# Start-up activation-table warm-up on the Scalar engine: its source, destination and semaphore threshold, in a hex-grid convolution kernel with group norm

A Trainium2 kernel in raw Bass, reviewed for correctness before it was run.

## The reference

~~~python
import numpy as np
import jax
import jax.numpy as jnp
def _softmax(x, axis=-1):
    return jax.nn.softmax(x, axis=axis)
def _gelu(x):
    return jax.nn.gelu(x, approximate=True)
def _silu(x):
    return jax.nn.silu(x)
def _sigmoid(x):
    return jax.nn.sigmoid(x)
def _layernorm(x, axis=-1, eps=1e-5):
    m = jnp.mean(x, axis=axis, keepdims=True)
    v = jnp.var(x, axis=axis, keepdims=True)
    return (x - m) / jnp.sqrt(v + eps)
def _scatter_add(tgt, idx, src, axis=0):
    return tgt.at[idx].add(src)
def _segment_sum(src, seg, n):
    return jax.ops.segment_sum(src, seg, n)
kernel_name = 'mk_conv_preact_d1_conv_nchw64_01a86f'
def setup_inputs(seed: int = 0):
    np.random.seed(seed)
    _w = jnp.asarray
    def _rec_inputs():
        import jax
        import jax.numpy as jnp
        _gk = jax.random.key(seed)
        x = -0.000125 + 0.9999 * jax.random.normal(jax.random.fold_in(_gk, 1), (2048, 64, 16, 16), jnp.float32)
        return x
    x = _rec_inputs()
    def _L0_conv_setup():
        import jax
        import jax.numpy as jnp
        import numpy as np
        DST_R = np.array([1, 1, 2, 3, 4, 4, 6, 7, 8, 10, 11, 12, 14, 14, 15, 16, 17, 17, 16, 15, 14, 14, 12, 10, 8, 6, 4, 4, 3, 2])
        DST_C = np.array([3, 5, 7, 9, 10, 11, 13, 13, 14, 15, 15, 16, 15, 16, 15, 14, 13, 11, 9, 7, 6, 5, 3, 2, 1, 0, 0, 1, 1, 2])
        SRC_R = np.array([13, 13, 14, 15, 16, 16, 6, 7, 8, 10, 11, 12, 2, 2, 3, 4, 5, 5, 4, 3, 2, 2, 12, 10, 8, 6, 16, 16, 15, 14])
        SRC_C = np.array([15, 5, 7, 9, 10, 11, 1, 1, 2, 3, 3, 4, 3, 4, 3, 2, 1, 11, 9, 7, 6, 5, 15, 14, 13, 12, 12, 13, 13, 14])
        _UP = np.zeros((4, 4), np.float32)
        _UP[[0, 0, 1, 2, 2], [0, 1, 1, 1, 2]] = 1
        _LEFT = np.zeros((4, 4), np.float32)
        _LEFT[[1, 2, 2, 2, 3], [1, 0, 1, 2, 1]] = 1
        _RIGHT = np.zeros((4, 4), np.float32)
        _RIGHT[[1, 2, 2, 2, 3], [1, 1, 2, 3, 3]] = 1
        def _out_mask():
            m = np.ones((16, 16), np.float32)
            for i in range(9):
                m[i, 7 + i:16] = 0
            for i in range(7):
                m[9 + i, 0:i + 1] = 0
            m[0, 4:7] = 0
            m[1, 6:8] = 0
            m[2, 8] = 0
            m[3, 9] = 0
            m[6, 12] = 0
            m[7, 13] = 0
            m[8, 14] = 0
            m[9, 14] = 0
            m[10, 14] = 0
            m[11, 15] = 0
            m[13:, 14:] = 0
            m[15, 13] = 0
            m[15, 7:9] = 0
            m[13, 5] = 0
            m[14, 6] = 0
            m[8, 0] = 0
            m[9, 1] = 0
            m[7, 0] = 0
            m[3, 0] = 0
            m[0:3, 0:2] = 0
            m[0, 2] = 0
            return m
        OUT_MASK = _out_mask()
        def _conv(x, w, b):
            y = jax.lax.conv_general_dilated(x, w, window_strides=(2, 2), padding='VALID', dimension_numbers=('NCHW', 'OIHW', 'NCHW'))
            return y + b[None, :, None, None]
        key = jax.random.key(seed)
        ks = jax.random.split(key, 7)
        B, C, O = (2048, 64, 64)
        x = jax.random.normal(ks[0], (B, C, 16, 16), dtype=jnp.float32)
        w_up = jax.random.normal(ks[1], (O, C, 4, 4), dtype=jnp.float32) * 0.05
        b_up = jax.random.normal(ks[2], (O,), dtype=jnp.float32) * 0.05
        w_left = jax.random.normal(ks[3], (O, C, 4, 4), dtype=jnp.float32) * 0.05
        b_left = jax.random.normal(ks[4], (O,), dtype=jnp.float32) * 0.05
        w_right = jax.random.normal(ks[5], (O, C, 4, 4), dtype=jnp.float32) * 0.05
        b_right = jax.random.normal(ks[6], (O,), dtype=jnp.float32) * 0.05
        return {'x': x, 'w_up': w_up, 'b_up': b_up, 'w_left': w_left, 'b_left': b_left, 'w_right': w_right, 'b_right': b_right}
    _L0_conv_all = _L0_conv_setup()
    _L0_conv_in = {k: v for k, v in _L0_conv_all.items() if k in ('w_up', 'b_up', 'w_left', 'b_left', 'w_right', 'b_right', )}
    del _L0_conv_all
    return {
        "x": x,
        "L0_conv_w_up": _L0_conv_in["w_up"],
        "L0_conv_b_up": _L0_conv_in["b_up"],
        "L0_conv_w_left": _L0_conv_in["w_left"],
        "L0_conv_b_left": _L0_conv_in["b_left"],
        "L0_conv_w_right": _L0_conv_in["w_right"],
        "L0_conv_b_right": _L0_conv_in["b_right"],
    }
def reference(x, L0_conv_w_up, L0_conv_b_up, L0_conv_w_left, L0_conv_b_left, L0_conv_w_right, L0_conv_b_right):
    import jax
    import jax.numpy as jnp
    def _L0_conv_ref(x, w_up, b_up, w_left, b_left, w_right, b_right):
        import jax
        import jax.numpy as jnp
        import numpy as np
        DST_R = np.array([1, 1, 2, 3, 4, 4, 6, 7, 8, 10, 11, 12, 14, 14, 15, 16, 17, 17, 16, 15, 14, 14, 12, 10, 8, 6, 4, 4, 3, 2])
        DST_C = np.array([3, 5, 7, 9, 10, 11, 13, 13, 14, 15, 15, 16, 15, 16, 15, 14, 13, 11, 9, 7, 6, 5, 3, 2, 1, 0, 0, 1, 1, 2])
        SRC_R = np.array([13, 13, 14, 15, 16, 16, 6, 7, 8, 10, 11, 12, 2, 2, 3, 4, 5, 5, 4, 3, 2, 2, 12, 10, 8, 6, 16, 16, 15, 14])
        SRC_C = np.array([15, 5, 7, 9, 10, 11, 1, 1, 2, 3, 3, 4, 3, 4, 3, 2, 1, 11, 9, 7, 6, 5, 15, 14, 13, 12, 12, 13, 13, 14])
        _UP = np.zeros((4, 4), np.float32)
        _UP[[0, 0, 1, 2, 2], [0, 1, 1, 1, 2]] = 1
        _LEFT = np.zeros((4, 4), np.float32)
        _LEFT[[1, 2, 2, 2, 3], [1, 0, 1, 2, 1]] = 1
        _RIGHT = np.zeros((4, 4), np.float32)
        _RIGHT[[1, 2, 2, 2, 3], [1, 1, 2, 3, 3]] = 1
        def _out_mask():
            m = np.ones((16, 16), np.float32)
            for i in range(9):
                m[i, 7 + i:16] = 0
            for i in range(7):
                m[9 + i, 0:i + 1] = 0
            m[0, 4:7] = 0
            m[1, 6:8] = 0
            m[2, 8] = 0
            m[3, 9] = 0
            m[6, 12] = 0
            m[7, 13] = 0
            m[8, 14] = 0
            m[9, 14] = 0
            m[10, 14] = 0
            m[11, 15] = 0
            m[13:, 14:] = 0
            m[15, 13] = 0
            m[15, 7:9] = 0
            m[13, 5] = 0
            m[14, 6] = 0
            m[8, 0] = 0
            m[9, 1] = 0
            m[7, 0] = 0
            m[3, 0] = 0
            m[0:3, 0:2] = 0
            m[0, 2] = 0
            return m
        OUT_MASK = _out_mask()
        def _conv(x, w, b):
            y = jax.lax.conv_general_dilated(x, w, window_strides=(2, 2), padding='VALID', dimension_numbers=('NCHW', 'OIHW', 'NCHW'))
            return y + b[None, :, None, None]
        xp = jnp.pad(x, ((0, 0), (0, 0), (1, 1), (1, 1)))
        xp = xp.at[:, :, DST_R, DST_C].set(xp[:, :, SRC_R, SRC_C])
        up = _conv(xp, w_up * jnp.asarray(_UP), b_up)
        left = _conv(xp, w_left * jnp.asarray(_LEFT), b_left)
        right = _conv(xp, w_right * jnp.asarray(_RIGHT), b_right)
        B, O = (up.shape[0], up.shape[1])
        out = jnp.zeros((B, O, 16, 16), x.dtype)
        out = out.at[:, :, 0::2, 0::2].set(up)
        out = out.at[:, :, 1::2, 0::2].set(left)
        out = out.at[:, :, 1::2, 1::2].set(right)
        return out * jnp.asarray(OUT_MASK)
    def _gn(v, G=32, eps=1e-5):
        B_, C_, H_, W_ = v.shape
        g = v.reshape(B_, G, C_ // G, H_, W_)
        m = jnp.mean(g, axis=(2, 3, 4), keepdims=True)
        s = jnp.var(g, axis=(2, 3, 4), keepdims=True)
        return ((g - m) / jnp.sqrt(s + eps)).reshape(v.shape)
    def _ln_c(v, eps=1e-6):
        m = jnp.mean(v, axis=1, keepdims=True)
        s = jnp.var(v, axis=1, keepdims=True)
        return (v - m) / jnp.sqrt(s + eps)
    def _ln_t(v, eps=1e-5):
        m = jnp.mean(v, axis=-1, keepdims=True)
        s = jnp.var(v, axis=-1, keepdims=True)
        return (v - m) / jnp.sqrt(s + eps)
    def _to_tokens(v):
        B_, C_, H_, W_ = v.shape
        return v.reshape(B_, C_, H_ * W_).transpose(0, 2, 1)
    def _from_tokens(t, like):
        B_, C_, H_, W_ = like.shape
        return t.transpose(0, 2, 1).reshape(B_, C_, H_, W_)
    x = x + _L0_conv_ref(_gn(x), L0_conv_w_up, L0_conv_b_up, L0_conv_w_left, L0_conv_b_left, L0_conv_w_right, L0_conv_b_right)
    return x
_drawn_inputs = setup_inputs
def setup_inputs(seed=0):
    import zlib
    import numpy as np
    out = dict(_drawn_inputs(seed))
    spreads = {}
    factors = {'L0_conv_b_up': 3.672, 'L0_conv_b_left': 3.646, 'L0_conv_b_right': 3.064}
    for name, (base, spread) in spreads.items():
        noise = np.random.default_rng([zlib.crc32(name.encode()), seed]).standard_normal(out[name].shape)
        drawn = base * np.exp(spread * noise) if base else spread * noise
        out[name] = jnp.asarray(drawn.astype(out[name].dtype))
    for name, factor in factors.items():
        out[name] = (out[name] * factor).astype(out[name].dtype)
    return out
~~~

## The kernel before

This version failed with a data race:

~~~text
RaceCondition: Single-core race (core 0)
WRITE(ident) without proper synchronization with prior op READ(ident) which is Activation instruction #1, but this WRITE is only synchronized with Activation instructions through #0.
Prior Instruction I-2065 : ACT Activation wait:S[cleared]>=1 out=[dt.float32@std_set:[[16, 128], [1, 1]]] in=[dt.float16@ident_set:[[128, 128], [1, 1]], 0, 1, 0] func=ActivationFunctionType.Sqrt 
Current Instruction I-2857 :  PL TensorScalarAffineSelect out=[dt.float16@ident_set:[[128, 128], [1, 128]]] in=[R[Pool_val_1065353216_2858], dt.float16@ident_set:[[128, 128], [1, 128]]] base=0 pattern=[[-1, 128]] channel_multiplier=1 compare_op=AluOpType.not_equal fill_value=nan  update:S[cleared]++1
~~~

~~~python
from contextlib import ExitStack
import concourse.bass as bass
import numpy as np
from concourse import mybir
F32 = mybir.dt.float32
F16 = mybir.dt.float16
I32 = mybir.dt.int32
ALU = mybir.AluOpType
ACT = mybir.ActivationFunctionType
AX = mybir.AxisListType
P = 128
B, C, HW = 2048, 64, 16
PIX = HW * HW
G = 16
NCHUNK = B // (2 * G)
SLOTS = 8
ROUNDS = NCHUNK // SLOTS
LAG = 2
GD = 7
GD0 = 10
EPS = 1e-5
GROUP = 2 * PIX
X_SCALE = 2048.0
W_SCALE = 512.0
TP = 18
T_PAIR = 17 * TP
H_PAIR = 8 * 27 + 9
def t_at(r, c):
    return TP * (r - 1) + c
def h_at(r, c):
    return 27 * (r // 2) - 18 + c if r % 2 == 0 else 27 * (r // 2) + (c - 1) // 2
UP, LEFT, RIGHT = range(3)
TAPS = [
    [(0, 0), (0, 1), (1, 1), (2, 1), (2, 2)],
    [(1, 1), (2, 0), (2, 1), (2, 2), (3, 1)],
    [(1, 1), (2, 1), (2, 2), (2, 3), (3, 3)],
]
OUT_AT = [(0, 0), (1, 0), (1, 1)]
NT = 5
NTAP = 3 * NT
NPART = 2 * NTAP
BANKS = [
    [(UP, 2, 0, 3, 2, 1, 6, (6,)), (UP, 3, 0, 2, 2, 1, 6, (6,))],
    [(LEFT, 2, 0, 2, 2, 1, 6, (6,)), (LEFT, 3, 1, 2, 2, 1, 6, (6,)), (LEFT, 1, 1, 2, 5, 2, 4, (4,))],
    [(RIGHT, 2, 0, 2, 2, 1, 7, (6, 7)), (RIGHT, 3, 0, 2, 2, 1, 6, (6,)), (RIGHT, 0, 1, 2, 7, 3, 2, (2,))],
    [(UP, 1, 1, 2, 6, 3, 3, (3,)), (LEFT, 0, 1, 2, 7, 4, 2, (2,)), (RIGHT, 1, 0, 2, 5, 3, 4, (4,))],
]
NB = len(BANKS)
BANK_COLS = [sum(r[3] * r[6] for r in rects) * G for rects in BANKS]
BANK_AT = [sum(BANK_COLS[:j]) for j in range(NB)]
PIECES = [
    (4, -1, 6, 2, 1, 14), (3, -1, 4, 4, 2, 8), (5, 1, 3, 4, 2, 7),
    (2, 2, 2, 14, 7, 6), (1, 3, 2, 16, 8, 2), (10, 16, 1, 2, 1, 1),
]
DVE_PIECES = 3
ZERO_CELLS = [(6, 14, 2), (10, 17, 1)]
QUARTER = G // 4
WRAPS = [
    (t_at(1, 3), t_at(13, 15), [(13 * TP + 13, -11 * TP - 11, 2), (TP - 1, TP - 1, 4)]),
    (t_at(1, 5), t_at(13, 5), [(13 * TP, -11 * TP, 2), (TP + 2, TP + 2, 4)]),
    (t_at(6, 0), t_at(6, 12), [(13, -11, 2), (2 * TP + 1, 2 * TP + 1, 4)]),
    (t_at(4, 1), t_at(16, 13), [(10 * TP + 5, -14 * TP - 7, 2), (9, -3, 2)]),
    (t_at(7, 13), t_at(7, 1), [(4 * TP + 2, 4 * TP + 2, 2)]),
]
PREP_BANKS = 8
STAT_OPS = 11
def starts(k):
    return isinstance(k, int) and k == 0
def view(tensor, at, dims, first=0, parts=P):
    full = tensor[:, ]
    row = full.ap[0][0]
    return bass.AP(full.tensor, full.offset + first * row + at, [[row, parts]] + [list(d) for d in dims])
def hex_conv(nc, x, w_up, b_up, w_left, b_left, w_right, b_right, out):
    ctx = ExitStack()
    with ctx:
        def sb(name, shape, dt):
            return ctx.enter_context(nc.sbuf_tensor(name, shape, dt))
        def sem(name):
            return ctx.enter_context(nc.semaphore(name))
        x_dram = x.rearrange("(n g h) c r q -> n (h c) g (r q)", g=G, h=2)
        out_dram = out.rearrange("(n g h) c r q -> n (h c) g (r q)", g=G, h=2)
        xs = sb("xs", [P, SLOTS, G * PIX], F32)
        tn = [sb(f"tn{b}", [P, G * T_PAIR], F32) for b in range(2)]
        hi = [sb(f"hi{b}", [P, G * H_PAIR], F16) for b in range(2)]
        lo = [sb(f"lo{b}", [P, G * H_PAIR], F16) for b in range(2)]
        wts = sb("wts", [P, NPART, P], F16)
        res = sb("res", [P, sum(BANK_COLS)], F32)
        ident = sb("ident", [P, P], F16)
        bias = sb("bias", [P, 3], F32)
        stats = sb("stats", [P, 2, G, 12], F32)
        msum = sb("msum", [P, G], F32)
        dev = sb("dev", [P, G, 4], F32)
        vsum = sb("vsum", [P, G], F32)
        var = sb("var", [P, G], F32)
        std = sb("std", [P, G], F32)
        small = sb("small", [P, 4, G], F32)
        rstd = sb("rstd", [P, G], F32)
        nmr = sb("nmr", [P, G], F32)
        wmax = sb("wmax", [P, 6], F32)
        psum = [ctx.enter_context(nc.psum_tensor(f"bank{j}", [P, 512], F32)) for j in range(2 * NB)]
        raw = xs[:, SLOTS - 1, 0:3 * C * 16]
        raw_v = raw.rearrange("p (t c k) -> p t c k", t=3, k=16)
        used = xs[:, SLOTS - 2, 0:NTAP * C]
        used_v = used.rearrange("p (n c) -> p n c", n=NTAP)
        blocks = xs[:, SLOTS - 2, NTAP * C:3 * NTAP * C].bitcast(F16)
        blocks_v = blocks.rearrange("p (n c) -> p n c", n=NPART)
        loaded = [sem(f"loaded{s}") for s in range(SLOTS)]
        stored = [sem(f"stored{s}") for s in range(SLOTS)]
        w_loaded = sem("w_loaded")
        quarter = [sem(f"quarter{n}") for n in range(3)]
        cleared = sem("cleared")
        taps_used = sem("taps_used")
        w_step = sem("w_step")
        w_high = sem("w_high")
        w_low = sem("w_low")
        bn_done = sem("bn_done")
        stat_step = sem("stat_step")
        var_ready = sem("var_ready")
        std_ready = sem("std_ready")
        norm_ready = sem("norm_ready")
        t_dve = sem("t_dve")
        t_act = sem("t_act")
        t_ready = sem("t_ready")
        hi_ready = sem("hi_ready")
        lo_ready = sem("lo_ready")
        lo_small = sem("lo_small")
        bank_full = sem("bank_full")
        bank_empty = sem("bank_empty")
        bank_added = sem("bank_added")
        def t_image(b, g):
            return view(tn[b], g * T_PAIR + t_at(1, 1), [(TP, HW), (1, HW)])
        def wait_t_free(engine, k):
            if starts(k) or starts(k - 1):
                engine.wait_ge(cleared, 2)
            else:
                engine.wait_ge(lo_ready, k - 1)
        def x_image(s, g):
            return xs[:, s, g * PIX:(g + 1) * PIX].rearrange("p (r q) -> p r q", q=HW)
        def t_piece(b, piece):
            r, c, rows, dr, dc, w = piece
            return view(tn[b], t_at(r, c), [(T_PAIR, G), (dr * TP + dc, rows), (1 + r % 2, w)])
        def h_piece(part, piece):
            r, c, rows, dr, dc, w = piece
            step = 27 * (dr // 2) + (dc if r % 2 == 0 else dc // 2)
            return view(part, h_at(r, c), [(H_PAIR, G), (step, rows), (1, w)])
        def unload_weights(engine, copy, j):
            n = min(4, NPART - 4 * j)
            engine.wait_ge(bank_full, j + 1)
            copy(wts[:, 4 * j:4 * j + n, :].rearrange("p n o -> p (n o)"),
                 psum[j][:, 0:n * P]).then_inc(bank_empty, 1)
        block = ctx.enter_context(nc.Block())
        @block.sync
        def _(sp):
            def load(i, s):
                sp.dma_start(xs[:, s, :].rearrange("p (g q) -> p g q", g=G),
                             x_dram[SLOTS * i + s]).then_inc(loaded[s], 16)
            def store(i, s):
                sp.wait_ge(bank_added, NB * (SLOTS * i + s + 1))
                sp.dma_start(out_dram[SLOTS * i + s],
                             xs[:, s, :].rearrange("p (g q) -> p g q", g=G)).then_inc(stored[s], 16)
            for n in range(4):
                pairs = slice(QUARTER * n, QUARTER * (n + 1))
                sp.dma_start(xs[:, 0, :].rearrange("p (g q) -> p g q", g=G)[:, pairs],
                             x_dram[0][:, pairs]).then_inc(quarter[n] if n < 3 else loaded[0], 16)
            for t, w in enumerate((w_up, w_left, w_right)):
                for h in range(2):
                    sp.dma_start(raw[C * h:C * h + C, t * C * 16:(t + 1) * C * 16],
                                 w.rearrange("o c a b -> o (c a b)")).then_inc(w_loaded, 16)
            for t, b in enumerate((b_up, b_left, b_right)):
                for h in range(2):
                    sp.dma_start(bias[C * h:C * h + C, t:t + 1],
                                 b.rearrange("(o a) -> o a", a=1)).then_inc(w_loaded, 16)
            for s in range(1, SLOTS - 2):
                load(0, s)
            sp.wait_ge(bank_empty, PREP_BANKS)
            load(0, SLOTS - 2)
            def step(i, s, more=True):
                store(i, s)
                if s:
                    if more:
                        sp.wait_ge(stored[s - 1], 16 * (i + 1))
                        load(i + 1, s - 1)
                else:
                    if not starts(i):
                        sp.wait_ge(stored[SLOTS - 1], 16 * i)
                    load(i, SLOTS - 1)
            for s in range(SLOTS):
                step(0, s)
            with sp.Fori(1, ROUNDS - 1) as i:
                for s in range(SLOTS):
                    step(i, s)
            for s in range(SLOTS):
                step(ROUNDS - 1, s, more=False)
            for s in range(SLOTS):
                sp.wait_ge(stored[s], 16 * ROUNDS)
        @block.vector
        def _(dve):
            def bn(ahead, g0, g1):
                if ahead is None:
                    return
                i, s = ahead
                if g0 == 0:
                    dve.wait_ge(loaded[s], 16 * (i + 1))
                for g in range(g0, g1):
                    last = nc.vector.bn_stats(stats[:, s % 2, g, 0:6], xs[:, s, g * PIX:(g + 1) * PIX])
                if g1 == G:
                    last.then_inc(bn_done, 1)
            def moments(k, b, ahead=None):
                done = STAT_OPS * k
                means = stats[:, b, :, 1:11:3]
                m2s = stats[:, b, :, 2:12:3]
                nc.vector.stream_shuffle(stats[:, b, :, 6:12], stats[:, b, :, 0:6],
                                         [p ^ 1 for p in range(32)]).then_inc(stat_step, 1)
                bn(ahead, 0, 1)
                dve.wait_ge(stat_step, done + 1)
                nc.vector.reduce_sum(msum[:], means, axis=AX.X).then_inc(stat_step, 1)
                bn(ahead, 1, 2)
                dve.wait_ge(stat_step, done + 2)
                nc.vector.scalar_tensor_tensor(dev[:], msum[:].unsqueeze(2).to_broadcast([P, G, 4]), -0.25, means,
                                               op0=ALU.mult, op1=ALU.add).then_inc(stat_step, 1)
                bn(ahead, 2, 3)
                dve.wait_ge(stat_step, done + 3)
                nc.vector.tensor_tensor(dev[:], dev[:], dev[:], ALU.mult).then_inc(stat_step, 1)
                bn(ahead, 3, 4)
                dve.wait_ge(stat_step, done + 4)
                nc.vector.scalar_tensor_tensor(dev[:], dev[:], float(PIX // 2), m2s,
                                               op0=ALU.mult, op1=ALU.add).then_inc(stat_step, 1)
                bn(ahead, 4, 5)
                dve.wait_ge(stat_step, done + 5)
                nc.vector.reduce_sum(vsum[:], dev[:], axis=AX.X).then_inc(stat_step, 1)
                bn(ahead, 5, 6)
                dve.wait_ge(stat_step, done + 6)
                nc.vector.tensor_scalar(var[:], vsum[:], 1.0 / GROUP, EPS,
                                        ALU.mult, ALU.add).then_inc(var_ready, 1)
                bn(ahead, 6, 7)
            def norms(k, ahead=None):
                done = STAT_OPS * k + 6
                dve.wait_ge(std_ready, k + 1)
                nc.vector.reciprocal(small[:, 0], std[:]).then_inc(stat_step, 1)
                bn(ahead, 7, 8)
                dve.wait_ge(stat_step, done + 1)
                nc.vector.tensor_tensor(small[:, 1], small[:, 0], small[:, 0], ALU.mult).then_inc(stat_step, 1)
                bn(ahead, 8, 9)
                dve.wait_ge(stat_step, done + 2)
                nc.vector.tensor_tensor(small[:, 2], small[:, 1], var[:], ALU.mult).then_inc(stat_step, 1)
                bn(ahead, 9, 10)
                dve.wait_ge(stat_step, done + 3)
                nc.vector.tensor_scalar(small[:, 3], small[:, 2], -0.5 * X_SCALE, 1.5 * X_SCALE,
                                        ALU.mult, ALU.add).then_inc(stat_step, 1)
                dve.wait_ge(stat_step, done + 4)
                nc.vector.tensor_tensor(rstd[:], small[:, 3], small[:, 0], ALU.mult).then_inc(stat_step, 1)
                dve.wait_ge(stat_step, done + 5)
                nc.vector.scalar_tensor_tensor(nmr[:], msum[:], -0.25, rstd[:],
                                               op0=ALU.mult, op1=ALU.mult).then_inc(norm_ready, 1)
            def normalise(k, s, pairs=GD):
                dve.wait_ge(norm_ready, k + 1)
                wait_t_free(dve, k)
                for g in range(pairs):
                    last = nc.vector.tensor_scalar(t_image(s % 2, g), x_image(s, g), rstd[:, g:g + 1], nmr[:, g:g + 1],
                                                   ALU.mult, ALU.add)
                last.then_inc(t_dve, 1)
            def wrap(k, b, more):
                dve.wait_ge(t_dve, k + 1)
                dve.wait_ge(t_act, k + 1)
                for n, (dst, src, dims) in enumerate(WRAPS):
                    if more and n == len(WRAPS) - 1:
                        dve.wait_ge(bn_done, k + 2)
                    last = nc.vector.tensor_copy(view(tn[b], dst, [(T_PAIR, G)] + [(d, n) for d, _, n in dims]),
                                                 view(tn[b], src, [(T_PAIR, G)] + [(d, n) for _, d, n in dims]))
                last.then_inc(t_ready, 1)
            def low_small(k, b):
                dve.wait_ge(hi_ready, k + 1)
                for piece in PIECES[-DVE_PIECES:]:
                    last = nc.vector.tensor_tensor(h_piece(lo[b], piece), t_piece(b, piece),
                                                   h_piece(hi[b], piece), ALU.subtract)
                last.then_inc(lo_small, 1)
            def step(i, s, more=True):
                k = SLOTS * i + s
                ahead = (i, s + 1) if s < SLOTS - 1 else (i + 1, 0)
                if not more:
                    ahead = None
                moments(k, s % 2, ahead)
                norms(k, ahead)
                normalise(k, s)
                low_small(k - 1, (s - 1) % 2)
                bn(ahead, 10, G)
                wrap(k, s % 2, more)
            for n in range(3):
                dve.wait_ge(quarter[n], 16)
                for g in range(QUARTER * n, QUARTER * (n + 1)):
                    nc.vector.bn_stats(stats[:, 0, g, 0:6], xs[:, 0, g * PIX:(g + 1) * PIX])
            dve.wait_ge(loaded[0], 16)
            bn((0, 0), 3 * QUARTER, G)
            dve.wait_ge(bn_done, 1)
            moments(0, 0)
            norms(0)
            normalise(0, 0, GD0)
            dve.wait_ge(taps_used, 1)
            nc.vector.reduce_max(wmax[:, 0:1], used, axis=AX.X, apply_absolute_value=True).then_inc(w_step, 1)
            dve.wait_ge(w_step, 1)
            nc.vector.tensor_scalar(wmax[:, 1:2], wmax[:, 0:1], 1e-30, None, ALU.max).then_inc(w_step, 1)
            dve.wait_ge(w_step, 2)
            nc.vector.tensor_scalar(wmax[:, 2:3].bitcast(I32), wmax[:, 1:2].bitcast(I32), 0x7F800000, None,
                                    ALU.bitwise_and).then_inc(w_step, 1)
            dve.wait_ge(w_step, 3)
            nc.vector.reciprocal(wmax[:, 3:4], wmax[:, 2:3]).then_inc(w_step, 1)
            nc.vector.tensor_scalar(wmax[:, 5:6], wmax[:, 2:3], 1.0 / (W_SCALE * X_SCALE), None,
                                    ALU.mult).then_inc(w_step, 1)
            dve.wait_ge(w_step, 5)
            nc.vector.tensor_scalar(wmax[:, 4:5], wmax[:, 3:4], W_SCALE, None, ALU.mult).then_inc(w_step, 1)
            dve.wait_ge(w_step, 6)
            nc.vector.tensor_scalar(used, used, wmax[:, 4:5], None, ALU.mult).then_inc(w_step, 1)
            wrap(0, 0, False)
            dve.wait_ge(w_step, 7)
            dve.wait_ge(cleared, 1)
            for h in range(2):
                rows = slice(C * h, C * h + C)
                last = nc.vector.tensor_copy(blocks_v[rows, 0:NTAP, rows], used_v[rows])
            last.then_inc(w_high, 1)
            dve.wait_ge(w_high, 1)
            for h in range(2):
                rows = slice(C * h, C * h + C)
                last = nc.vector.tensor_tensor(blocks_v[rows, NTAP:NPART, rows], used_v[rows],
                                               blocks_v[rows, 0:NTAP, rows], ALU.subtract)
            last.then_inc(w_low, 1)
            for j in range(0, PREP_BANKS, 2):
                bn((0, 1), 2 * j, 2 * j + 4)
                unload_weights(dve, nc.vector.tensor_copy, j)
            dve.wait_ge(bn_done, 2)
            for s in range(1, SLOTS):
                step(0, s)
            with dve.Fori(1, ROUNDS - 1) as i:
                for s in range(SLOTS):
                    step(i, s)
            for s in range(SLOTS):
                step(ROUNDS - 1, s, more=s < SLOTS - 1)
            low_small(NCHUNK - 1, (NCHUNK - 1) % 2)
        @block.scalar
        def _(act):
            def root(k):
                act.wait_ge(var_ready, k + 1)
                nc.scalar.activation(std[:], var[:], ACT.Sqrt).then_inc(std_ready, 1)
            def normalise(k, s, g0):
                act.wait_ge(norm_ready, k + 1)
                wait_t_free(act, k)
                for g in range(g0, G):
                    last = nc.scalar.activation(t_image(s % 2, g), x_image(s, g), ACT.Identity,
                                                bias=nmr[:, g:g + 1], scale=rstd[:, g:g + 1])
                last.then_inc(t_act, 1)
            def high(k, b):
                act.wait_ge(t_ready, k + 1)
                act.wait_ge(bank_full, PREP_BANKS + NB * (k - 1))
                for piece in PIECES:
                    last = nc.scalar.copy(h_piece(hi[b], piece), t_piece(b, piece))
                last.then_inc(hi_ready, 1)
            def evacuate(k, b, j):
                act.wait_ge(bank_full, PREP_BANKS + NB * k + j + 1)
                if not starts(k):
                    act.wait_ge(bank_added, NB * (k - 1) + j + 1)
                at = 0
                for n, rect in enumerate(BANKS[j]):
                    cols = rect[3] * rect[6] * G
                    if n and rect[0] == BANKS[j][n - 1][0]:
                        continue
                    cols = sum(q[3] * q[6] * G for q in BANKS[j][n:] if q[0] == rect[0])
                    last = nc.scalar.activation(res[:, BANK_AT[j] + at:BANK_AT[j] + at + cols],
                                                psum[NB * b + j][:, at:at + cols], ACT.Identity,
                                                bias=bias[:, rect[0]:rect[0] + 1], scale=wmax[:, 5:6])
                    at += cols
                last.then_inc(bank_empty, 1)
            def step(i, s, old=True):
                k = SLOTS * i + s
                root(k)
                if old:
                    evacuate(k - LAG, s % 2, 0)
                    evacuate(k - LAG, s % 2, 1)
                normalise(k, s, GD)
                if old:
                    evacuate(k - LAG, s % 2, 2)
                    evacuate(k - LAG, s % 2, 3)
                high(k, s % 2)
            act.wait_ge(cleared, 1)
            nc.scalar.activation(std[:, 0:1], ident[:, 0:1], ACT.Sqrt)
            root(0)
            act.wait_ge(w_loaded, 16 * 12)
            for t in range(3):
                for n, (a, b) in enumerate(TAPS[t]):
                    last = nc.scalar.copy(used_v[:, t * NT + n], raw_v[:, t, :, 4 * a + b])
            last.then_inc(taps_used, 1)
            normalise(0, 0, GD0)
            high(0, 0)
            for j in range(1, PREP_BANKS, 2):
                unload_weights(act, nc.scalar.copy, j)
            for s in range(1, SLOTS):
                step(0, s, old=s >= LAG)
            with act.Fori(1, ROUNDS) as i:
                for s in range(SLOTS):
                    step(i, s)
            for k in range(NCHUNK - LAG, NCHUNK):
                for j in range(NB):
                    evacuate(k, k % 2, j)
        @block.gpsimd
        def _(pool):
            nc.gpsimd.memset(ident[:], 0.0)
            nc.gpsimd.memset(blocks.bitcast(F32), 0.0).then_inc(cleared, 1)
            for t in tn:
                nc.gpsimd.memset(view(t, t_at(1, 17), [(T_PAIR, G), (TP, HW), (1, 2)]), 0.0)
                nc.gpsimd.memset(view(t, t_at(1, 0), [(T_PAIR, G), (1, 1)]), 0.0)
                nc.gpsimd.memset(view(t, t_at(17, 1), [(T_PAIR, G), (1, TP - 1)]), 0.0)
            for part in (*hi, *lo):
                for r, c, n in ZERO_CELLS:
                    nc.gpsimd.memset(view(part, h_at(r, c), [(H_PAIR, G), (1, n)]), 0.0)
            pool.wait_ge(cleared, 1)
            nc.gpsimd.affine_select(out=ident[:], in_=ident[:], compare_op=ALU.not_equal, fill=1.0,
                                    base=0, pattern=[[-1, P]], channel_multiplier=1).then_inc(cleared, 1)
            def low(k, b):
                pool.wait_ge(hi_ready, k + 1)
                for piece in PIECES[:-DVE_PIECES]:
                    last = nc.gpsimd.tensor_tensor(h_piece(lo[b], piece), t_piece(b, piece),
                                                   h_piece(hi[b], piece), ALU.subtract)
                last.then_inc(lo_ready, 1)
            def add(k, s, j):
                pool.wait_ge(bank_empty, PREP_BANKS + NB * k + j + 1)
                at = BANK_AT[j]
                for t, r0, c0, rows, dr, dc, w, kept in BANKS[j]:
                    x0 = s * G * PIX + HW * (2 * r0 + OUT_AT[t][0]) + 2 * c0 + OUT_AT[t][1]
                    xstep = 2 * HW * dr + 2 * dc
                    pieces = [(0, rows, 0, kept[0])]
                    if kept[-1] > kept[0]:
                        pieces.append((rows - 1, 1, kept[0], kept[-1] - kept[0]))
                    for row, nrow, col, width in pieces:
                        onto = view(xs, x0 + row * xstep + 2 * col, [(PIX, G), (xstep, nrow), (2, width)])
                        last = nc.gpsimd.tensor_tensor(
                            onto, view(res, at + row * w + col, [(rows * w, G), (w, nrow), (1, width)]),
                            onto, ALU.add)
                    at += rows * w * G
                last.then_inc(bank_added, 1)
            def step(i, s, old=True):
                k = SLOTS * i + s
                if old:
                    for j in range(NB):
                        add(k - LAG, (s - LAG) % SLOTS, j)
                low(k, s % 2)
            for s in range(SLOTS):
                step(0, s, old=s >= LAG)
            with pool.Fori(1, ROUNDS) as i:
                for s in range(SLOTS):
                    step(i, s)
            for k in range(NCHUNK - LAG, NCHUNK):
                for j in range(NB):
                    add(k, k % SLOTS, j)
        @block.tensor
        def _(pe):
            pe.wait_ge(w_low, 1)
            pe.wait_ge(cleared, 2)
            for j in range(PREP_BANKS):
                for n in range(4 * j, min(4 * j + 4, NPART)):
                    last = nc.tensor.matmul(psum[j][:, (n - 4 * j) * P:(n - 4 * j + 1) * P], blocks_v[:, n, :],
                                            ident[:], start=True, stop=True)
                last.then_inc(bank_full, 1)
            pe.wait_ge(bank_empty, PREP_BANKS)
            def taps(part, rect, tap):
                t, r0, c0, rows, dr, dc, w, _ = rect
                r, c = 2 * r0 + tap[0], 2 * c0 + tap[1]
                odd = r % 2
                step = 27 * dr + (dc if odd else 2 * dc)
                return view(part, h_at(r, c), [(H_PAIR, G), (step, rows), (1 if odd else 2, w)])
            def convolve(k, b):
                pe.wait_ge(lo_ready, k + 1)
                pe.wait_ge(lo_small, k + 1)
                for j, rects in enumerate(BANKS):
                    pe.wait_ge(bank_empty, NB * k + j + 1)
                    at = 0
                    for q, rect in enumerate(rects):
                        cols = rect[3] * rect[6] * G
                        for n, tap in enumerate(TAPS[rect[0]]):
                            for m, (wpart, xpart) in enumerate(((0, hi[b]), (0, lo[b]), (1, hi[b]))):
                                last = nc.tensor.matmul(
                                    psum[NB * b + j][:, at:at + cols], wts[:, wpart * NTAP + NT * rect[0] + n, :],
                                    taps(xpart, rect, tap), start=(q == 0 and n == 0 and m == 0),
                                    stop=(n == NT - 1 and m == 2), skip_group_check=True)
                        at += cols
                    last.then_inc(bank_full, 1)
            with pe.Fori(0, NCHUNK // 2) as i:
                for b in range(2):
                    convolve(2 * i + b, b)
_INS = ["x", "L0_conv_w_up", "L0_conv_b_up", "L0_conv_w_left", "L0_conv_b_left", "L0_conv_w_right", "L0_conv_b_right"]
def kernel(**inputs):
    import concourse.bacc as _bacc
    from concourse.bass_utils import run_bass_kernel_spmd as _run
    nc = _bacc.Bacc("TRN2", target_bir_lowering=False, num_devices=1,
                     dynamic_dma_scratch_size=4096)
    arrays, args = {}, []
    for name in _INS:
        a = np.ascontiguousarray(inputs[name])
        arrays[f"in_{name}"] = a
        args.append(nc.dram_tensor(f"in_{name}", a.shape, mybir.dt.from_np(a.dtype), kind="ExternalInput").ap())
    shape = arrays["in_x"].shape
    out = nc.dram_tensor("out_0", shape, F32, kind="ExternalOutput").ap()
    hex_conv(nc, *args, out)
    r = _run(nc, [arrays], core_ids=[0])
    return r.results[0]["out_0"]
~~~

## The change

The kernel applies group norm, a wrapped hexagonal convolution as three masked stride-2 tap sets, and a residual add. It streams 64 chunks through eight SBUF slots with hand-placed semaphores on all five engines. Before the first real square root, the Scalar engine runs a tiny Sqrt so that the table load happens while the first data arrives. This version makes that warm-up read the identity matrix only after it is finished, and gives it a one-column scratch tensor `warm` instead of a column of `std`.

~~~diff
--- before.py
+++ after.py
@@ -92,8 +92,9 @@
         dev = sb("dev", [P, G, 4], F32)
         vsum = sb("vsum", [P, G], F32)
         var = sb("var", [P, G], F32)
         std = sb("std", [P, G], F32)
+        warm = sb("warm", [P, 1], F32)
         small = sb("small", [P, 4, G], F32)
         rstd = sb("rstd", [P, G], F32)
         nmr = sb("nmr", [P, G], F32)
         wmax = sb("wmax", [P, 6], F32)
@@ -378,10 +379,10 @@
                 if old:
                     evacuate(k - LAG, s % 2, 2)
                     evacuate(k - LAG, s % 2, 3)
                 high(k, s % 2)
-            act.wait_ge(cleared, 1)
-            nc.scalar.activation(std[:, 0:1], ident[:, 0:1], ACT.Sqrt)
+            act.wait_ge(cleared, 2)
+            nc.scalar.activation(warm[:], ident[:, 0:1], ACT.Sqrt)
             root(0)
             act.wait_ge(w_loaded, 16 * 12)
             for t in range(3):
                 for n, (a, b) in enumerate(TAPS[t]):
~~~

## The check

The check is the build for the chip, then a run in the instruction-level simulator with its race detector on. The run must end, and the outputs must be finite and agree with the reference within bounds. The ways it can end:

A. it passes
B. a data race: two accesses to the same memory (SBUF, PSUM or DRAM) that nothing orders, a PSUM bank conflict among them
C. a semaphore race: a wait that different increments can meet, or an increment or clear that is not ordered with a wait and can change what the wait sees
D. deadlock or hang: instructions wait on each other for ever, whether the build finds the cycle, the simulator stops, or the run times out
E. NaN or inf turns up in an output or on the way
F. wrong values: finite, but they differ from the reference by more than the check allows
G. a read of memory that was never written or still holds another tile's data, or an access out of bounds
H. the build refuses the kernel: no space, an operand or instruction that the hardware rules do not allow, or a check of the builder such as low-precision accumulation
I. the chip stops the program with an error

## The review, before the run

**The changed lines.** Pool increments `cleared` twice: after `memset(blocks...)` and after the `affine_select` that rewrites `ident`. The Scalar engine now waits with `act.wait_ge(cleared, 2)`, so its read of `ident[:, 0:1]` follows the last write of `ident`. After that PE and ACT only read it.
- Pool reaches the second increment through memsets and its own `wait_ge(cleared, 1)`, so the later wait closes no cycle.
- `warm` has one writer and no reader. The input is 0 or 1, so Sqrt is finite.
- SBUF use is about 216.5 KB per partition. Four more bytes fit in 224 KiB less the 4 KiB scratch.

The old run stopped early, so everything after it needs checking.

**Start-up.**
- ACT waits for `w_loaded` at 192, which is all twelve DMAs.
- `w_step` counts 1 to 7 as waited.
- `high(0,0)` waits for `bank_full` 4. PE reaches 8 after `w_low` without needing any unload, and DVE needs no `hi_ready` before `w_low`.
- `bank_empty` gets four increments from DVE and four from ACT. PE and SP first wait for all 8; PE's later waits for 1 to 8 are already met.
- Slot 6 (`used`, `blocks`) is reloaded after `bank_empty` 8. Slot 7 (`raw`) is reloaded after `bank_added` 4. Both follow their last readers.

**Steady state.**
- `stat_step` rises 11 per chunk (6 in `moments`, 5 in `norms`), matching `STAT_OPS`.
- `std`: `root(k+1)` waits for `var_ready` k+2, which follows DVE's reciprocal of chunk k.
- `rstd`/`nmr`: `wrap(k)` waits for `t_act` k+1 before DVE rewrites them.
- `tn[b]`: both writers wait for `lo_ready` k-1. `low_small(k-2)` precedes `norm_ready` k+1 in DVE order.
- `hi`/`lo`: `high(k)` waits for `bank_full` 8+4(k-1), so `convolve(k-2)` has ended. Pool and DVE writes to `lo` follow `hi_ready`.
- PSUM: `convolve(k)` bank j waits for 4k+j+1, which for k=2 is 9+j, exactly `evacuate(0,j)`.
- `res`: `evacuate(k,j)` waits for `bank_added` 4(k-1)+j+1.
- Slots: DVE step k needs chunk k+1 loaded, hence chunk k-6 added, which Pool does in step k-4. There is no cycle, and 64 chunks are loaded and stored.

**Same-engine order inside `wrap`.** The five copies run without waits on each other. Expanding `WRAPS` gives all 30 reference pairs, and no source cell is a destination cell, so none reads another's output.

**Least trusted place: `lo[b]`.** Pool and DVE write interleaved strided pieces of it at once, with nothing ordering them. Piece rows are disjoint in the `h_at` layout. Piece 0 starts at cell 35 (row 3, col 17), and piece 1 touches 26 and 198. None meets the DVE pieces at rows 1, 2, 10 (col 16), 16 and 17. A byte-exact detector is content; a bounding-box one would object.

**Uninitialised reads.** Every tap of every rectangle was checked against the stored columns. The widest, RIGHT rows 2 and 4, use row 6 cols up to 15 and row 10 col 17; `ZERO_CELLS` supplies 6:14–15 and 10:17, and the last piece supplies 10:16. Odd rows are only read at odd columns. Cell 198 receives a neighbour's value, but no tap reads it.

**PSUM bits.** Only the first matmul in a bank sets `start`; later rectangles use disjoint columns with clear bits and overwrite. This is the one-`first_mm`-per-bank idiom in the Trainium skill's "PSUM — Partial Sum Buffer". The largest bank is 512 columns.

**Numerics.** Normalised values times 2048 stay near 12,000, inside fp16. The hi/lo split drops only lo×lo. The power-of-two weight scale is undone by `wmax[:, 5:6]`. The kept columns match `OUT_MASK`, including RIGHT row 9 with seven columns.

Chances: A 86%, B 6%, C 2%, D 1%, E 1%, F 2%, G 1%, H 1%, I 0%.

Forecast: A.

## The result

The version passed the check.

## Why

**The changed lines.** The earlier report names one conflict. The Activation read of `ident[:, 0:1]` had only waited for `cleared` 1, and Pool's `affine_select` later wrote `ident` with nothing ordering it after that read.

Pool increments `cleared` exactly twice, on `memset(blocks...)` and on `affine_select`. `act.wait_ge(cleared, 2)` therefore puts the read after the last write of `ident`. No later line writes it; PE only reads it, behind its own `pe.wait_ge(cleared, 2)`.

Before its second increment Pool waits only on its own first one, so the higher threshold closes no cycle. A threshold of 3 would never have been met, and `root(0)`, then DVE at `std_ready`, would have hung (not run).

The old value was harmless: `ident` held 0 or 1, and `root(0)` overwrote the result. The detector objected to the unordered access, whatever the value.

**`warm`.** It has one writer and no reader. By the lines, this edit alone would have left the reported race in place, because the source was still `ident`. Whether the new threshold alone would pass, with the warm-up still writing `std[:, 0:1]` just ahead of `root(0)`, is not run.

**SBUF space.** The tensors sum to 216,488 bytes per partition. With `dynamic_dma_scratch_size=4096` that leaves room in 229,376. A 16 KiB reserve would leave about 212,800, so the small scratch appears to be needed; a build without it is not run.

**PSUM banks.** `convolve(k)` waits for `bank_empty` NB*k+j+1. Preparation gives 8 and `evacuate(k-2, j)` brings the count to 8+4(k-2)+j+1, the same number.

DVE and ACT both increment `bank_empty` during preparation. `pe.wait_ge(bank_empty, PREP_BANKS)` and the same wait on SP take all eight, so no wait depends on which came first.

**`tn`, `hi`, `lo`.** `wait_t_free` asks for `lo_ready` k-1, so `low(k-2)` has finished with `tn[b]`. `high(k)` waits for `bank_full` PREP_BANKS + NB*(k-1), so `convolve(k-2)` has finished with `hi[b]` and `lo[b]`, and both writers of `lo` wait for `hi_ready` after that.

**Two engines in one `lo[b]`.** Per image DVE writes cells 1–2, 11–16, 133, 207–212 and 221–222. Pool's piece 0 ends its row-10 run at cell 132, its piece 1 starts at 26 and ends at 198; all of Pool's cells lie from 26 to 198, and none is 133. A width of 15 in piece 0 would collide at 133. The detector accepted these interleaved writes.

**`wrap`.** No source cell of the 30 pairs is a destination, and no destination repeats, so the five copies need no order among themselves.

**Numbers.** In `convolve` only the first matmul of a bank sets `start` (in preparation every matmul does, each a whole group); later rectangles use other columns whose bits are clear, and overwrite. A `start` on each rectangle's first matmul would clear bits only over finished sums, since rectangles run one after another. The order-sensitive slip would be interleaving them.

`norms` adds a Newton step to the reciprocal of `std`, which guards against a loose square root.

**What the runs do not settle.** The old run stopped at its first race, so it says nothing about later code; only the pass does. The pass shows the whole chain held, without testing each wait by itself.

## On a chip

The pass leaves open how accurate Sqrt is on silicon: the Trainium skill's "ScalarE: Activation LUTs" gives it a loose generation budget, and the Newton step in `norms` should reduce such an error greatly. It also leaves open whether the early table load still hides behind the first DMAs, now that the warm-up waits for all of Pool's clearing; no timing is shown.

## The review in hindsight

The forecast was right. The deciding step was to count both increments of `cleared`, note that the second sits on the last writer of `ident`, and conclude that "After that PE and ACT only read it."

The second useful step was to distrust code that the stopped run had never vouched for, and to work through the two-chunk reuse distances with numbers. The doubt about `lo[b]` was well placed: two engines write one tensor there with nothing ordering them, and in the code it is the cell arithmetic that shows them disjoint. The pass agrees with that arithmetic.

One real weakness is that some claims carry little of their working. "Every tap of every rectangle was checked" is followed by the widest cases and a few remarks, so a reader cannot repeat it from the text. The review rightly credits the threshold with ordering the read, but it does not add that `warm` by itself would have left the reported conflict.

## What to carry to other kernels

When an engine reads a buffer that compute instructions build in several steps, wait for the last write's increment, and where several engines write it, for the last write of each; where DMAs fill it, wait for all of them, as `w_loaded` at 192 does here. A threshold that covers only the first write leaves the next write racing with the read unless something else orders them, even where the value read does not matter. When a wait threshold is raised, count every increment of that semaphore and check that no engine making them waits, directly or through another engine, for anything the waiter does after that wait, before it has made them. After a run that stopped at its first race, check the later code afresh, because that run has not cleared it.
